# A change to a kernel

A Trainium2 kernel in raw Bass. Each change is traced through the code before it is run; then its result is given, and at the end why.

## The inputs

The reference program's inputs, by name, type and shape:

~~~text
L0_attn_x: float32 [2, 1024, 512]
L0_attn_wq: float32 [512, 512]
L0_attn_wk: float32 [512, 512]
L0_attn_wv: float32 [512, 512]
L0_attn_wo: float32 [512, 512]
L0_ffn_W_base: float32 [512, 512]
L0_ffn_b_base: float32 [512]
L0_ffn_W_router: float32 [8, 512]
L0_ffn_A_stack: float32 [8, 16, 512]
L0_ffn_B_stack: float32 [8, 512, 16]
~~~

## The kernel

This version passes the check below. Parts that the changes do not touch are left out, as marked.

~~~python
from contextlib import ExitStack
import numpy as np
import concourse.bass as bass
from concourse import mybir
F32 = mybir.dt.float32
F32R = mybir.dt.float32r
BF16 = mybir.dt.bfloat16
U32 = mybir.dt.uint32
ACT = mybir.ActivationFunctionType
ALU = mybir.AluOpType
AX = mybir.AxisListType
P = 128
B, S, D = 2, 1024, 512
H, HD = 32, 16
E, R = 8, 16
ER = E * R
KT = D // P
CHUNK = 512
CHUNKS = S // CHUNK
TPC = CHUNK // P
NCH = B * CHUNKS
QH = 4
NG = H // QH
ROUNDS = B * NG
GW = QH * HD
TT = S // P
PARTS = 3
SLOTS = 6
KROWS = SLOTS * HD
MROWS = KROWS + 2
THETA = 10000.0
EPS = 1e-5
SCALE = float(HD) ** -0.5
LORA_SCALE = 32.0 / R
MASKED = -1e30
RING = 3
# ... lines 37 to 44 stand in the diff
        width = (i + 1) * P
        for part, w in enumerate([min(width, CHUNK)] + ([width - CHUNK] if width > CHUNK else [])):
            per = min(QH, CHUNK // w)
# ... lines 48 to 51 left out
def preln_block(nc, x, wq, wk, wv, wo, w_base, b_base, w_router, a_stack, b_stack, cos_t, sin_t, consts, out):
    tasks = max_tasks()
    NT = len(tasks)
    units = [(1, j) for j in range(TT)] + [(0, j) for j in range(TPC)]
    NU = len(units)
    assert NU % RING == 0 and NT % 2 == 0 and ROUNDS % RING == 1
    last_of = {1: TT - 1, 0: TPC - 1}
    width = [CHUNK - max(0, j - c * TPC) * P for c, j in units]
# ... lines 60 to 68 stand in the diff
            if f == LATE + 2:
                here.append("M1")
        if piece == (3, 2):
            here.append("R")
        given = upto
        extras[piece] = here
    extras["end"] = ["M0"]
    order = [e for here in extras.values() for e in here]
    turn_of = {e: k for k, e in enumerate(e for e in order if e != "R")}
# ... lines 78 to 83 stand in the diff
            return ctx.enter_context(nc.sbuf_tensor(name, shape, dt))
        def sem(name):
            return ctx.enter_context(nc.semaphore(name))
        v_all = sb("v_all", [P, TT, ROUNDS * GW])
# ... lines 88 to 91 left out
        wo_hl = sb("wo_hl", [P, 2, KT, D], F32R)
# ... lines 93 to 95 left out
        bias = sb("bias", [P, D])
# ... lines 97 to 101 left out
        ident = cst[:, 0:P]
        iota = cst[:, 3 * P:3 * P + E]
        KB = 256
        def slicer(tensor):
            return lambda at, n: tensor[:, int(at * KB):int((at + n) * KB)]
        with ExitStack() as stage:
            def own(name, shape, dt=F32):
                return stage.enter_context(nc.sbuf_tensor(name, shape, dt))
            w_hl = own("w_hl", [P, 2, 3, KT, D], F32R)
            xT_hl = own("xT_hl", [P, 2, 2, KT, CHUNK], F32R)
            region = slicer(own("arena1", [P, 44 * KB]))
        xin = region(0, 8).rearrange("p (t d) -> p t d", t=TPC)
        cs = region(8, 8).rearrange("p (w n) -> p w n", w=2)
        qf, ro, sw, r1 = (region(16 + 4 * k, 4).rearrange("p (s n) -> p s n", s=2) for k in range(4))
# ... lines 116 to 134 stand in the diff
            xnT_hl = stage.enter_context(nc.sbuf_tensor("xnT_hl", [P, FLIGHT, 2, KT, P], F32R))
            hT_hl = stage.enter_context(nc.sbuf_tensor("hT_hl", [P, FLIGHT, 2, P], F32R))
            region = slicer(stage.enter_context(nc.sbuf_tensor("arena3", [P, 17 * KB], F32)))
# ... lines 138 to 140 left out
        ps = ctx.enter_context(nc.psum_tensor("ps", [P, 8, 512], F32))
        outs = nc.dram_tensor("outs", [ROUNDS, QH, 2 * HD, S], F32).ap()
        recs = nc.dram_tensor("recs", [ROUNDS, QH, S], F32).ap()
        pieces = nc.dram_tensor("pieces", [2, PARTS, ROUNDS, QH, HD, S], BF16).ap()
        stats = small[:, 0:24].rearrange("p (t n) -> p t n", t=4)
        mv = small[:, 24:32].rearrange("p (t n) -> p t n", t=4)
        veps = small[:, 32:36]
        rstd = small[:, 36:40]
        mhalf = small[:, 40:44]
# ... lines 150 to 155 left out
        w0 = small[:, 132:136]
        w1 = small[:, 136:140]
        comb0 = small[:, 144:176].rearrange("p (u n) -> p u n", u=4)
# ... lines 159 to 169 stand in the diff
        carried = sem("carried")
        stats_done, eps_added = sem("stats_done"), sem("eps_added")
        m1_ready, rc_ready = sem("m1_ready"), sem("rc_ready")
        dve_step = sem("dve_step")
        tp_ready, xT_ready = sem("tp_ready"), sem("xT_ready")
        qk_ready, qf_ready = sem("qk_ready"), sem("qf_ready")
        v_ready, v_copied = sem("v_ready"), sem("v_copied")
# ... lines 177 to 183 stand in the diff
        bank_filled, bank_emptied = sem("bank_filled"), sem("bank_emptied")
        late_reduced, nm_ready = sem("late_reduced"), sem("nm_ready")
        k_scores, exp_done, pv_done = sem("k_scores"), sem("exp_done"), sem("pv_done")
        o_copied, ot_stored = sem("o_copied"), [sem(f"ot_stored{c}") for c in range(CHUNKS)]
        dens_loaded, rec_ready, rec_stored = sem("dens_loaded"), sem("rec_ready"), sem("rec_stored")
        att_loaded, rcb_loaded = ([sem(f"{n}_loaded{v}") for v in range(2)] for n in ("att", "rcb"))
        divided = sem("divided")
        xr_loaded, tiles_there = sem("xr_loaded"), sem("tiles_there")
        ath_ready, atl_ready, wo_ready = sem("ath_ready"), sem("atl_ready"), sem("wo_ready")
        x1_ready, aggr3, eps3, rstd3, xn3 = (sem(n) for n in ("x1_ready", "aggr3", "eps3", "rstd3", "xn3"))
        xnT_ready, xnh_ready, xnl_ready, ar_ready = (sem(n) for n in ("xnT_ready", "xnh_ready", "xnl_ready", "ar_ready"))
        x1b_ready, gap_ready, ex_ready, h_ready = (sem(n) for n in ("x1b_ready", "gap_ready", "ex_ready", "h_ready"))
# ... lines 196 to 202 stand in the diff
        PV_DONE = RING + ROUNDS * NU
        PERIOD = 2 * RING
        LOOPED = (ROUNDS - 1 - RING) // PERIOD * PERIOD
        assert LOOPED == 2 * PERIOD
        def tile_of(n):
            return n % NG // 2 * B + n // NG
        def looped_tile(i, u):
# ... lines 210 to 216 stand in the diff
                return RING_BANK + turn(n, e) % BANKS
            return RING_BANK + (FIRST_TURNS + s * TURNS + turn_of[e]) % BANKS
        def all_steps(eng, step, after={}):
# ... lines 220 to 225 left out
                    step(i * FLIGHT + FLIGHT + u, u)
            for t in range(TILES - FLIGHT, TILES + 2):
                step(t, t % FLIGHT)
# ... lines 229 to 235 stand in the diff
                return wb_hl[:, :, g], bank
            if g == KT:
                return ar_hl[:, :, :, 0:ER], bank.rearrange("p (k n) -> p k n", k=KT)
            if g == KT + 1:
                return ar_hl[:, :, :, ER:ER + E], bank[:, 0:KT * E].rearrange("p (k n) -> p k n", k=KT)
            return bt_hl[:], bank
        def alone(eng):
            eng.sem_inc(carried, 1)
        block = ctx.enter_context(nc.Block())
        xrows = x.rearrange("b (c t p) d -> (b c) p t d", c=CHUNKS, p=P)
        @block.sync
        def _(sp):
            for done in (*stored, *y_stored):
# ... lines 249 to 282 stand in the diff
                        src = pieces[qk, part].rearrange("n h d t -> d n h t")[:, bass.ds(n, 1)].rearrange("d n h t -> d (n h) t")
# ... lines 284 to 289 stand in the diff
                    sp.dma_start(qs[KROWS + a:KROWS + a + 1, s, c].rearrange("p h (i t) -> p (h i) t", t=P),
                                 mrow[0:QH * TPC, c, a, :]).then_inc(rows_loaded[c], 16)
            def store_outputs(n, cc):
# ... lines 293 to 295 left out
                dst = outs[bass.ds(n, 1), :, :, c * CHUNK:(c + 1) * CHUNK].rearrange("n h r q -> (n h r) q")
# ... lines 297 to 318 left out
            def sp_round(n, u, tile, load=True):
# ... lines 320 to 323 left out
                load_outputs(n, tile, u % 2)
                if load:
# ... lines 326 to 335 stand in the diff
            for n in range(LOOPED, ROUNDS - 1):
                sp_round(n, n % PERIOD, tile_of(n), n + RING < ROUNDS)
                if n == ROUNDS - RING:
                    sp.wait_ge(vs_ready, ROUNDS)
                    sp.dma_start(xrf.rearrange("p (t d) -> p t d", d=D), x.rearrange("b (j p) d -> p (b j) d", p=P)).then_inc(
# ... lines 341 to 355 left out
        def _(pool):
            nc.gpsimd.memset(mhalf, -0.5).then_inc(half_ready, 1)
            pool.sem_inc(p3_ready, 2)
# ... lines 359 to 394 stand in the diff
                nc.gpsimd.tensor_copy(vs[:, s, :, :, 0:HD], src).then_inc(vs_ready, 1)
            def divide(n, tile, half):
# ... lines 397 to 402 left out
            def pool_round(n, u, tile, gather=True):
                if gather:
                    pool.wait_ge(pv_done, RING + NU * (n + 1))
                    pool.wait_ge(divided, n + 2)
                    gather_v(n + RING, u % RING)
                pool.wait_ge(vs_ready, n + RING + 1 if gather else ROUNDS)
# ... lines 409 to 414 stand in the diff
            for n in range(LOOPED, ROUNDS - 1):
                pool_round(n, n % PERIOD, tile_of(n), n + RING < ROUNDS)
# ... lines 417 to 436 left out
            pool.wait_ge(divided, 2 + ROUNDS - 1)
            pool.sem_inc(tiles_there, TILES - TT)
            low_att(0, 0)
            pool.sem_inc(x1b_ready, FLIGHT)
            all_steps(pool, pool_step, {1: divide_last})
# ... lines 442 to 479 stand in the diff
                for hp in range(2):
                    act.wait_ge(k_scores, 2 * NU * n + 2 * u + hp + 1)
                    if hp == 0:
                        act.wait_ge(pv_done, NU * n + u + 1)
                    nc.scalar.activation(pr[:, slot, 2 * hp:2 * hp + 2, 0:w], ps[:, KS_BANK + 2 * hp:KS_BANK + 2 * hp + 2, 0:w],
                                         ACT.Exp, scale=SCALE).then_inc(exp_done, 1)
            def copy_output(n, cc, done):
                act.wait_ge(pv_done, RING + NU * n + done)
# ... lines 488 to 503 stand in the diff
            act_round(ROUNDS - 1)
            def act_step(t, u):
# ... lines 506 to 522 left out
        def _(dve):
            steps = [0]
            def link(ins, base):
# ... lines 526 to 586 stand in the diff
                dve.wait_ge(bank_filled, turn(n, e) + 1)
                src = ps[:, ring_bank(n, s, e), 0:per * w].rearrange("p (h n) -> p h n", h=per)
                if i < TPC:
                    nc.vector.tensor_reduce(nm[:, 0, h:h + per, i], src, AX.X, ALU.max, negate=True).then_inc(bank_emptied, 1)
                else:
                    nc.vector.tensor_reduce(mxp[:, h:h + per, i - TPC, part], src, AX.X, ALU.max).then_inc(bank_emptied, 1)
                    if e == LATE - 1:
                        dve.wait_ge(bank_emptied, BANKS + turn(n, e) + 1)
                        nc.vector.tensor_reduce(nm[:, 1], mxp[:], AX.X, ALU.max, negate=True).then_inc(nm_ready, 1)
            def split_rows(n, s, e, m):
                c = ("M0", "M1").index(e)
                dve.wait_ge(bank_filled, turn(n, e) + 1)
                if not (isinstance(m, int) and m == 0):
                    dve.wait_ge(rows_loaded[c], m * 32)
                rows = ps[0:QH * TPC, ring_bank(n, s, e), 0:P]
                nc.vector.tensor_copy(mrow[0:QH * TPC, c, 0], rows).then_inc(m1_ready, 1)
                dve.wait_ge(m1_ready, 2 * m + 2 - c)
                nc.vector.tensor_tensor(mrow[0:QH * TPC, c, 1], rows, mrow[0:QH * TPC, c, 0], ALU.subtract).then_inc(
                    bank_emptied, 1)
            def reciprocals(n):
# ... lines 607 to 614 stand in the diff
                    for e in order:
                        if e in ("M1", "M0"):
                            split_rows(n, u, e, n + 1)
# ... lines 618 to 689 left out
        def _(pe):
            mm, tr = nc.tensor.matmul, nc.tensor.transpose
            pe.wait_ge(consts_loaded, 16)
            def three_products(out_ap, stationary, moving, first, last_of_group):
# ... lines 694 to 734 stand in the diff
                        last = tr(bank[:, o * P:(o + 1) * P], wb_st[:, o, g * P:(g + 1) * P], ident)
                    elif g == KT:
                        last = tr(bank[:, o * P:(o + 1) * P], a_st[:, o * P:(o + 1) * P], ident)
                    elif g == KT + 1:
                        last = tr(bank[:, o * E:(o + 1) * E], r_st[:, o * P:(o + 1) * P], cst[0:E, 0:E])
# ... lines 740 to 747 stand in the diff
                pe.wait_ge(bank_emptied, turn(n, e) + 1)
                if e in ("M1", "M0"):
                    c = ("M0", "M1").index(e)
                    if c == 1:
                        pe.wait_ge(nm_ready, n + 2)
                    else:
                        pe.wait_ge(bank_emptied, BANKS + turn(n, NT - 1) + 1)
                    last = tr(ps[0:QH * TPC, bank, 0:P], nm[:, c].rearrange("p h i -> p (h i)"), ident)
                else:
                    i, part, h0, per, w = tasks[e]
                    v = (s + 1) % RING
                    diagonal = part * CHUNK + w == (i + 1) * P
                    for h in range(per):
                        o = ps[:, bank, h * w:(h + 1) * w]
                        last = mm(o, qs[0:KROWS, v, i // TPC, h0 + h, i % TPC * P:(i % TPC + 1) * P],
                                  ks[0:KROWS, v, h0 + h, part * CHUNK:part * CHUNK + w], start=True, stop=not diagonal)
                        if diagonal:
                            last = mm(o[:, w - P:w], ident_b[:], mask_q[:], start=False, stop=True)
                last.then_inc(bank_filled, 1)
# ... lines 767 to 790 left out
            def first_scores(n, s):
                pe.wait_ge(rows_loaded[1], 32 * n + 32)
                for hp in range(2):
                    key_scores(n, s, 0, hp)
            def pe_round(n, s, following=True):
# ... lines 796 to 801 stand in the diff
                    for k in range(3):
                        if k < 2:
                            key_scores(n, s, u, k)
                        else:
                            times_v(n, s, u - 1)
# ... lines 807 to 821 stand in the diff
                    pe_round(i * RING + u, u)
            pe_round(ROUNDS - 1, 0, False)
            pe.wait_ge(bank_emptied, MAXIMA_DONE)
# ... lines 825 to 865 left out
    cos_t = np.ascontiguousarray(np.cos(angle).T[pair]).astype(np.float32)
    sin_t = np.ascontiguousarray(np.sin(angle).T[pair] * sign[:, None]).astype(np.float32)
    consts = np.zeros((P, 3 * P + E), np.float32)
    consts[:, 0:P] = np.eye(P)
    row, col = np.arange(P)[:, None], np.arange(P)[None, :]
# ... lines 871 to 874 left out
def kernel(**inputs):
# ... lines 876 to 880 left out
    args = [nc.dram_tensor(n, a.shape, mybir.dt.from_np(a.dtype), kind="ExternalInput").ap() for n, a in arrays.items()]
    args.append(nc.dram_tensor("out", (B, S, D), F32, kind="ExternalOutput").ap())
# ... lines 883 to 885 left out
~~~

## The check

Each version is built for the chip and then run in the instruction-level simulator with its race detector on. The run must end, and the outputs must be finite and agree with the reference within bounds. A version can fail by a data race, a semaphore race, a deadlock, NaN or inf, wrong values, a read of memory that it has not written, or a refusal by the build. The simulator fills memory that was never written with NaN and refuses most reads of bytes that still belong to an earlier tile. The race detector takes semaphore waits and drains, with what follows from them, as order. Queue order serves between TensorE's matmuls and transposes, except in the row-tile case below; on another engine it does not order a compute instruction's write after an earlier compute instruction's read, whatever the distance. It also counts as data races, when nothing orders them, two engines on one PSUM bank and 32-partition quadrant, reads included; two matmuls from different row tiles of one tiling mode into one bank and quadrant; and two Pool instructions in which different Q7 cores both read or both write the same 16 partitions, the cores being counted from each operand's start partition. A wait on an engine's compute instruction covers its earlier compute instructions. Most reads of SBUF or PSUM bytes last written under another tensor's name are refused, padding included.

## Change 1, to the kernel above

~~~diff
--- before.py
+++ after.py
@@ -37,8 +37,10 @@
 FLIGHT = 2
 PC = 4
 TILES = B * TT
+K_WEIGHTS, V_WEIGHTS = 1, 3
+STATS_AT = 3
 WEIGHT_TURNS = KT + 3
-STAGED = 16 * (5 + KT)
+STAGED = 16 * (4 + KT)
 def max_tasks():
     tasks = []
     for i in [*range(TPC, TT), *range(TPC)]:
@@ -60,9 +62,10 @@
     pieces_of_work = [(u, k) for u in range(1, NU) for k in range(3)]
     spans = [width[u] if k < 2 else width[u - 1] for u, k in pieces_of_work]
     LATE = sum(t[0] >= TPC for t in tasks)
-    extras, turn_of, given = {}, {}, 0
+    FIRST = 2
+    extras, given = {"begin": [*range(FIRST)]}, FIRST
     for k, piece in enumerate(pieces_of_work):
-        upto = NT * sum(spans[:k + 1]) // sum(spans)
+        upto = max(given, NT * sum(spans[:k + 1]) // sum(spans))
         here = []
         for f in range(given, upto):
             here.append(f)
@@ -78,6 +81,17 @@
     TURNS = len(turn_of)
     FIRST_TURNS = NT + 2
     BANKS = 3
+    between = [("V", 0), ("V", 1), 0, 1, 2, 3, ("V", 2), 4, 5, 6, 7, 8, ("V", 3)]
+    late_turns = [("W", g) for g in range(WEIGHT_TURNS)]
+    for f in range(9, NT):
+        between.append(f)
+        if f % 4 == 0 and late_turns:
+            between.append(late_turns.pop(0))
+        if f == LATE + 2:
+            between.append("M1")
+    between.append("M0")
+    assert not late_turns
+    ring_order = [e for e in between if not isinstance(e, tuple)]
     assert given == NT and RING % BANKS == 0
     with ExitStack() as ctx:
         def sb(name, shape, dt=F32):
@@ -116,19 +130,19 @@
         pc = region(32, 12).bitcast(BF16).rearrange("p (s a n) -> p s a n", s=PC, a=PARTS)
         w_raw = v_all[:].rearrange("p t n -> p (t n)")[:, 0:3 * KT * D].rearrange("p (w k n) -> p w k n", w=3, k=KT)
         wb_st = region(0, 8).rearrange("p (o n) -> p o n", o=KT)
-        wo_st = region(16, 8).rearrange("p (k n) -> p k n", k=KT)
-        a_st = region(24, 2)
-        b_st = region(26, 2).rearrange("p (o e r) -> p o e r", o=KT, e=E)
-        r_st = region(28, 2)[0:E]
-        att = sb("att", [P, KT * B, S])
         with ExitStack() as stage:
-            region = slicer(stage.enter_context(nc.sbuf_tensor("arena2", [P, 92 * KB], F32)))
+            region = slicer(stage.enter_context(nc.sbuf_tensor("arena2", [P, 124 * KB], F32)))
         qs = region(0, 24).bitcast(BF16).rearrange("p (s c h n) -> p s c h n", s=RING, c=CHUNKS, h=QH)
         ks = region(24, 24).bitcast(BF16).rearrange("p (s h n) -> p s h n", s=RING, h=QH)
         pr = region(48, 24).rearrange("p (s h n) -> p s h n", s=RING, h=QH)
         vs = region(72, 12).rearrange("p (s j h d) -> p s j h d", s=RING, j=TT, h=QH)
         ot = region(84, 4).rearrange("p (c n) -> p c n", c=2)
         rcb = region(88, 4)
+        att = region(92, 32).rearrange("p (k n) -> p k n", k=KT * B)
+        wo_st = region(8, 8).rearrange("p (k n) -> p k n", k=KT)
+        a_st = region(32, 2)
+        b_st = region(34, 2).rearrange("p (o e r) -> p o e r", o=KT, e=E)
+        r_st = region(36, 2)[0:E]
         with ExitStack() as stage:
             stage.enter_context(nc.sbuf_tensor("last_slot", [P, 8 * KB], F32))
             at_hl = stage.enter_context(nc.sbuf_tensor("at_hl", [P, FLIGHT, 2, KT, P], F32R))
@@ -159,11 +173,11 @@
         comb = small[:, 176:208].rearrange("p (u n) -> p u n", u=4)
         lg = small[:, 208:240].rearrange("p (u n) -> p u n", u=4)
         comb1 = small[:, 240:272].rearrange("p (u n) -> p u n", u=4)
-        consts_loaded, staged = sem("consts_loaded"), sem("staged")
+        consts_loaded, staged_wb, staged = sem("consts_loaded"), sem("staged_wb"), sem("staged")
         weights_loaded = [sem(f"weights_loaded{w}") for w in range(3)]
         wh_ready, wl_ready, wl_ready_pool = sem("wh_ready"), sem("wl_ready"), sem("wl_ready_pool")
         xh_ready, wth_ready, tr_high = sem("xh_ready"), sem("wth_ready"), sem("tr_high")
-        tables_loaded = sem("tables_loaded")
+        tables_loaded = [sem(f"tables_loaded{c}") for c in range(CHUNKS)]
         x_loaded = sem("x_loaded")
         consts_ready, half_ready = sem("consts_ready"), sem("half_ready")
         aggr_done, rstd_ready, xn_ready = sem("aggr_done"), sem("rstd_ready"), sem("xn_ready")
@@ -177,7 +191,7 @@
         t1_ready, ro_ready, p1_ready, r1_ready, p2_ready, p3_ready = (
             sem(n) for n in ("t1_ready", "ro_ready", "p1_ready", "r1_ready", "p2_ready", "p3_ready"))
         stored = [sem(f"stored{s}") for s in range(PC)]
-        wt_ready, wt_copied = sem("wt_ready"), sem("wt_copied")
+        wt_ready, wt_copied, wo_low = sem("wt_ready"), sem("wt_copied"), sem("wo_low")
         ones_set, vs_ready = sem("ones_set"), sem("vs_ready")
         stack_loaded = [sem(f"stack_loaded{s}") for s in range(RING)]
         rows_loaded = [sem(f"rows_loaded{c}") for c in range(CHUNKS)]
@@ -196,7 +210,9 @@
         hT_ready, hh_ready, hl_ready = sem("hT_ready"), sem("hh_ready"), sem("hl_ready")
         y_psum, y_read = sem("y_psum"), sem("y_read")
         y_stored = [sem(f"y_stored{u}") for u in range(FLIGHT)]
-        TP, QK, VP = (0, 1), (2, 3, 4, 5), (6, 7)
+        TP, QK = (0, 1), (2, 3, 4, 5)
+        def v_bank(k, t):
+            return 2 if k == NCH - 1 and t == TPC - 1 else (7, 6)[t % 2]
         KS_BANK, RING_BANK, O_BANK = 0, 4, 7
         BASE, WO_BANK, XT_BANK, HT_BANK, AR_BANK = 0, 2, 4, 5, 6
         MAXIMA_DONE = BANKS + FIRST_TURNS + (ROUNDS - 1) * TURNS
@@ -210,7 +226,7 @@
             return i * (tile_of(PERIOD + u) - tile_of(u)) + tile_of(u)
         def turn(n, e):
             if isinstance(n, int) and n == -1:
-                return e if e in range(NT) else NT + ("M1", "M0").index(e)
+                return ring_order.index(e)
             return n * TURNS + (FIRST_TURNS + turn_of[e])
         def ring_bank(n, s, e):
             if isinstance(n, int):
@@ -229,7 +245,7 @@
         def has(t, ahead):
             return not isinstance(t, int) or 0 <= t + ahead < TILES
         def att_tile(t):
-            return att[:].rearrange("p (k b) n -> p k (b n)", b=B)[:, :, bass.ds(t * P, P)]
+            return att.rearrange("p (k b) n -> p k (b n)", b=B)[:, :, bass.ds(t * P, P)]
         def weight_turn(g):
             bank = ps[:, TP[g % 2]]
             if g < KT:
@@ -249,34 +265,15 @@
                 sp.sem_inc(done, 16)
             for done in ot_stored:
                 sp.sem_inc(done, 16)
+            sp.dma_start(xin, xrows[0]).then_inc(x_loaded, 16)
             sp.dma_start(cst[:], consts).then_inc(consts_loaded, 16)
-            sp.dma_start(xin, xrows[0]).then_inc(x_loaded, 16)
             for w, src in enumerate((wq, wk, wv)):
                 sp.dma_start(w_raw[:, w], src.rearrange("(k p) n -> p k n", p=P)).then_inc(weights_loaded[w], 16)
                 if w == 0:
-                    sp.dma_start(cs[:, 0], cos_t).then_inc(tables_loaded, 16)
-                    sp.dma_start(cs[:, 1], sin_t).then_inc(tables_loaded, 16)
-            for k in range(NCH):
-                b, c = k // CHUNKS, k % CHUNKS
-                for m in range(2 * KT):
-                    t = 2 * KT * k + m
-                    sp.wait_ge(p3_ready, 2 + t + 1)
-                    dst = pieces[m // KT].rearrange("a n h d t -> (n h d) a t")
-                    row = b * NG * GW + (m % KT) * P
-                    sp.dma_start(dst[row:row + P, :, c * CHUNK:(c + 1) * CHUNK], pc[:, t % PC]).then_inc(stored[t % PC], 16)
-                    if m == 0 and k + 1 < NCH:
-                        sp.wait_ge(tp_ready, TPC * (k + 1))
-                        sp.dma_start(xin, xrows[k + 1]).then_inc(x_loaded, 16)
-            sp.dma_start(wb_st, w_base.rearrange("(o p) n -> p o n", p=P)).then_inc(staged, 16)
-            sp.dma_start(a_st, a_stack.rearrange("e r n -> (e r) n")).then_inc(staged, 16)
-            sp.dma_start(r_st, w_router).then_inc(staged, 16)
-            for o in range(KT):
-                sp.dma_start(b_st[:, o], b_stack[:, o * P:(o + 1) * P, :].rearrange("e p r -> p e r")).then_inc(staged, 16)
-            sp.dma_start(wo_st, wo.rearrange("(k p) n -> p k n", p=P)).then_inc(staged, 16)
-            sp.dma_start(bias[:], b_base.partition_broadcast(P)).then_inc(staged, 16)
-            for s in range(PC):
-                sp.wait_ge(stored[s], 16 * (1 + NCH * 2 * KT // PC))
-            sp.wait_ge(v_copied, 2 + TPC * NCH)
+                    sp.dma_start(cs[:, 0, 0:CHUNK], cos_t[:, 0:CHUNK]).then_inc(tables_loaded[0], 16)
+                    sp.dma_start(cs[:, 1, 0:CHUNK], sin_t[:, 0:CHUNK]).then_inc(tables_loaded[0], 16)
+            sp.dma_start(cs[:, 0, CHUNK:S], cos_t[:, CHUNK:S]).then_inc(tables_loaded[1], 16)
+            sp.dma_start(cs[:, 1, CHUNK:S], sin_t[:, CHUNK:S]).then_inc(tables_loaded[1], 16)
             def load_round(n, s):
                 for qk, dst, use in ((0, qs, (0, 0, 0, 1, 1, 2)), (1, ks, (0, 1, 2, 0, 1, 0))):
                     for slot, part in enumerate(use):
@@ -284,6 +281,29 @@
                         if qk == 0:
                             src = src.rearrange("d h (c t) -> d c h t", c=CHUNKS)
                         sp.dma_start(dst[HD * slot:HD * (slot + 1), s], src).then_inc(stack_loaded[s], 16)
+            for k in range(NCH):
+                b, c = k // CHUNKS, k % CHUNKS
+                for m in range(2 * KT):
+                    t = 2 * KT * k + m
+                    if k == NCH - 1 and m == 2 * KT - 2:
+                        sp.wait_ge(qk_ready, NCH * 2 * KT)
+                        load_round(0, 0)
+                    sp.wait_ge(p3_ready, 2 + t + 1)
+                    dst = pieces[m // KT].rearrange("a n h d t -> (n h d) a t")
+                    row = b * NG * GW + (m % KT) * P
+                    sp.dma_start(dst[row:row + P, :, c * CHUNK:(c + 1) * CHUNK], pc[:, t % PC]).then_inc(stored[t % PC], 16)
+                    if m == 0:
+                        sp.wait_ge(tp_ready, TPC * (k + 1))
+                        if k + 1 < NCH:
+                            sp.dma_start(xin, xrows[k + 1]).then_inc(x_loaded, 16)
+                        else:
+                            sp.dma_start(wb_st, w_base.rearrange("(o p) n -> p o n", p=P)).then_inc(staged_wb, 16)
+            sp.dma_start(a_st, a_stack.rearrange("e r n -> (e r) n")).then_inc(staged, 16)
+            sp.dma_start(r_st, w_router).then_inc(staged, 16)
+            for o in range(KT):
+                sp.dma_start(b_st[:, o], b_stack[:, o * P:(o + 1) * P, :].rearrange("e p r -> p e r")).then_inc(staged, 16)
+            sp.dma_start(wo_st, wo.rearrange("(k p) n -> p k n", p=P)).then_inc(staged, 16)
+            sp.dma_start(bias[:], b_base.partition_broadcast(P)).then_inc(staged, 16)
             def load_rows(n, s, c):
                 sp.wait_ge(bank_emptied, BANKS + turn(n - 1, ("M0", "M1")[c]) + 1)
                 for a in range(2):
@@ -326,10 +346,16 @@
                     sp.wait_ge(pv_done, RING + NU * (n + 1))
                     load_round(n + RING, u % RING)
                 spread_reciprocals(n, u % 2)
-            for n in range(RING):
-                load_round(n, n)
+            for s in range(PC):
+                sp.wait_ge(stored[s], 16 * (1 + NCH * 2 * KT // PC))
+            sp.wait_ge(v_copied, 2 + TPC * NCH)
+            sp.wait_ge(wt_copied, WEIGHT_TURNS)
+            sp.wait_ge(wo_low, 1)
+            load_round(1, 1)
             for c in (1, 0):
                 load_rows(0, 0, c)
+            for n in range(2, RING):
+                load_round(n, n)
             with sp.Fori(0, LOOPED // PERIOD) as i:
                 for u in range(PERIOD):
                     sp_round(i * PERIOD + u, u, looped_tile(i, u))
@@ -359,36 +385,42 @@
             nc.gpsimd.memset(rc[:], 1.0).then_inc(dens_loaded, 16)
             pool.sem_inc(divided, 2)
             pool.wait_ge(half_ready, 1)
-            for w in (1, 2):
+            def low_weights(w):
                 pool.wait_ge(wh_ready, w + 1)
                 nc.gpsimd.tensor_tensor(w_hl[:, 1, w], w_raw[:, w], w_hl[:, 0, w].bitcast(F32), ALU.subtract).then_inc(
                     wl_ready_pool, 1)
-            pool.wait_ge(tables_loaded, 32)
-            with pool.Fori(0, B) as b:
-                for c in range(CHUNKS):
-                    k = b * CHUNKS + c
-                    pool.wait_ge(aggr_done, k + 1)
-                    alone(pool)
-                    nc.gpsimd.tensor_scalar(veps, mv[:, :, 1], EPS, 1.0, ALU.add, ALU.mult).then_inc(eps_added, 1)
-                    pool.wait_ge(eps_added, k + 1)
-                    nc.gpsimd.tensor_tensor(rstd, veps, mhalf, ALU.pow).then_inc(rstd_ready, 1)
-                    for m in range(2 * KT + 2):
-                        t = k * 2 * KT + m
-                        if m < 2 * KT:
-                            pool.wait_ge(qf_ready, t + 1)
-                            pool.wait_ge(r1_ready, t + 1)
-                            nc.gpsimd.tensor_tensor(ro[:, m % 2], qf[:, m % 2], cs[:, 0, c * CHUNK:(c + 1) * CHUNK],
-                                                    ALU.mult).then_inc(t1_ready, 1)
-                        if m >= 2:
-                            pool.wait_ge(p2_ready, t - 1)
-                            v = (m - 2) % PC
-                            nc.gpsimd.tensor_tensor(pc[:, v, 2], r1[:, m % 2], pc[:, v, 1], ALU.subtract).then_inc(p3_ready, 1)
+            def rstd_of(k):
+                pool.wait_ge(aggr_done, k + 1)
+                nc.gpsimd.tensor_scalar(veps, mv[:, :, 1], EPS, 1.0, ALU.add, ALU.mult).then_inc(eps_added, 1)
+                pool.wait_ge(eps_added, k + 1)
+                nc.gpsimd.tensor_tensor(rstd, veps, mhalf, ALU.pow).then_inc(rstd_ready, 1)
+            rstd_of(0)
+            for k in range(NCH):
+                c = k % CHUNKS
+                pool.wait_ge(tables_loaded[c], 32)
+                for m in range(2 * KT + 2):
+                    t = k * 2 * KT + m
+                    if m < 2 * KT:
+                        pool.wait_ge(qf_ready, t + 1)
+                        pool.wait_ge(r1_ready, t + 1)
+                        nc.gpsimd.tensor_tensor(ro[:, m % 2], qf[:, m % 2], cs[:, 0, c * CHUNK:(c + 1) * CHUNK],
+                                                ALU.mult).then_inc(t1_ready, 1)
+                    if m >= 2:
+                        pool.wait_ge(p2_ready, t - 1)
+                        v = (m - 2) % PC
+                        nc.gpsimd.tensor_tensor(pc[:, v, 2], r1[:, m % 2], pc[:, v, 1], ALU.subtract).then_inc(p3_ready, 1)
+                    if k == 0 and m in (K_WEIGHTS, V_WEIGHTS):
+                        low_weights(1 if m == K_WEIGHTS else 2)
+                    if m == STATS_AT and k + 1 < NCH:
+                        rstd_of(k + 1)
+            pool.wait_ge(qk_ready, NCH * 2 * KT)
+            pool.wait_ge(p3_ready, 2 + NCH * 2 * KT)
+            nc.gpsimd.memset(ks[KROWS:MROWS, 0], 1.0).then_inc(ones_set, 1)
+            pool.wait_ge(ones_set, 1)
+            pool.wait_ge(wth_ready, 2)
+            nc.gpsimd.tensor_tensor(wo_hl[:, 1], wo_st, wo_hl[:, 0].bitcast(F32), ALU.subtract).then_inc(wo_low, 1)
+            pool.wait_ge(wt_copied, KT)
             pool.wait_ge(v_copied, 2 + TPC * NCH)
-            pool.wait_ge(wt_copied, WEIGHT_TURNS + 1)
-            for s in range(PC):
-                pool.wait_ge(stored[s], 16 * (1 + NCH * 2 * KT // PC))
-            nc.gpsimd.memset(ks[KROWS:MROWS], 1.0).then_inc(ones_set, 1)
-            pool.wait_ge(ones_set, 1)
             nc.gpsimd.memset(vs[:, :, :, :, HD:2 * HD], 1.0).then_inc(ones_set, 1)
             def gather_v(n, s):
                 src = v_all[:, :, bass.ds(n * GW, GW)].rearrange("p j (h d) -> p j h d", h=QH)
@@ -409,6 +441,10 @@
                 divide(n, tile, u % 2)
             for n in range(RING):
                 gather_v(n, n)
+            pool.wait_ge(vs_ready, RING)
+            pool.wait_ge(wt_copied, WEIGHT_TURNS)
+            nc.gpsimd.memset(ks[KROWS:MROWS, 1:RING], 1.0).then_inc(ones_set, 1)
+            pool.wait_ge(ones_set, 3)
             with pool.Fori(0, LOOPED // PERIOD) as i:
                 for u in range(PERIOD):
                     pool_round(i * PERIOD + u, u, looped_tile(i, u))
@@ -442,38 +478,58 @@
         @block.scalar
         def _(act):
             act.sem_inc(v_copied, 2)
-            for w in range(3):
+            def high_weights(w):
                 act.wait_ge(weights_loaded[w], 16)
                 nc.scalar.copy(w_hl[:, 0, w], w_raw[:, w]).then_inc(wh_ready, 1)
-            with act.Fori(0, B) as b:
-                for c in range(CHUNKS):
-                    k = b * CHUNKS + c
-                    for t in range(TPC):
-                        act.wait_ge(tp_ready, k * TPC + t + 1)
-                        nc.scalar.copy(xT_hl[:, c, 0, :, t * P:(t + 1) * P],
-                                       ps[:, TP[t % 2]].rearrange("p (k n) -> p k n", k=KT)).then_inc(xh_ready, 1)
-                    for m in range(2 * KT + 2):
-                        t = k * 2 * KT + m
-                        if m < 2 * KT:
-                            act.wait_ge(qk_ready, t + 1)
-                            nc.scalar.copy(qf[:, m % 2], ps[:, QK[m % 4]]).then_inc(qf_ready, 1)
-                        if 1 <= m <= 2 * KT:
-                            v = (m - 1) % PC
-                            act.wait_ge(ro_ready, t)
-                            act.wait_ge(stored[v], 16 + 16 * (k * (2 * KT // PC) + (m - 1) // PC))
-                            nc.scalar.copy(pc[:, v, 0], ro[:, (m - 1) % 2]).then_inc(p1_ready, 1)
-                        if m >= 2:
-                            act.wait_ge(r1_ready, t + 1)
-                            nc.scalar.copy(pc[:, (m - 2) % PC, 1], r1[:, m % 2]).then_inc(p2_ready, 1)
-                    for t in range(TPC):
-                        act.wait_ge(v_ready, k * TPC + t + 1)
-                        nc.scalar.copy(v_all[:, c * TPC + t, bass.ds(b * D, D)], ps[:, VP[t % 2]]).then_inc(v_copied, 1)
-            act.wait_ge(staged, STAGED)
-            nc.scalar.copy(wo_hl[:, 0], wo_st).then_inc(wth_ready, 1)
-            for g in range(WEIGHT_TURNS):
-                act.wait_ge(wt_ready, g + 1)
-                dst, src = weight_turn(g)
-                nc.scalar.copy(dst[:, 0], src).then_inc(wth_ready, 1)
+            def high_x(k, t):
+                act.wait_ge(tp_ready, k * TPC + t + 1)
+                nc.scalar.copy(xT_hl[:, k % 2, 0, :, t * P:(t + 1) * P],
+                               ps[:, TP[t % 2]].rearrange("p (k n) -> p k n", k=KT)).then_inc(xh_ready, 1)
+            def copy_v(k, t):
+                act.wait_ge(v_ready, k * TPC + t + 1)
+                nc.scalar.copy(v_all[:, k % CHUNKS * TPC + t, k // CHUNKS * D:(k // CHUNKS + 1) * D], ps[:, v_bank(k, t)]).then_inc(
+                    v_copied, 1)
+            high_weights(0)
+            for t in range(TPC):
+                high_x(0, t)
+            for k in range(NCH):
+                for m in range(2 * KT + 2):
+                    t = k * 2 * KT + m
+                    if m < 2 * KT:
+                        act.wait_ge(qk_ready, t + 1)
+                        nc.scalar.copy(qf[:, m % 2], ps[:, QK[m % 4]]).then_inc(qf_ready, 1)
+                    if 1 <= m <= 2 * KT:
+                        v = (m - 1) % PC
+                        act.wait_ge(ro_ready, t)
+                        act.wait_ge(stored[v], 16 + 16 * (k * (2 * KT // PC) + (m - 1) // PC))
+                        nc.scalar.copy(pc[:, v, 0], ro[:, (m - 1) % 2]).then_inc(p1_ready, 1)
+                    if m >= 2:
+                        act.wait_ge(r1_ready, t + 1)
+                        nc.scalar.copy(pc[:, (m - 2) % PC, 1], r1[:, m % 2]).then_inc(p2_ready, 1)
+                    if k == 0 and m in (K_WEIGHTS, V_WEIGHTS):
+                        high_weights(1 if m == K_WEIGHTS else 2)
+                if k + 1 < NCH:
+                    copy_v(k, 0)
+                    copy_v(k, 1)
+                    high_x(k + 1, 0)
+                    high_x(k + 1, 1)
+                    copy_v(k, 2)
+                    high_x(k + 1, 2)
+                    high_x(k + 1, 3)
+                    copy_v(k, 3)
+            for e in between:
+                if e in range(NT) or e in ("M1", "M0"):
+                    continue
+                kind, g = e
+                if kind == "V":
+                    copy_v(NCH - 1, g)
+                else:
+                    act.wait_ge(wt_ready, g + 1)
+                    dst, src = weight_turn(g)
+                    nc.scalar.copy(dst[:, 0], src).then_inc(wth_ready, 1)
+                if e == ("W", 0):
+                    act.wait_ge(staged, STAGED)
+                    nc.scalar.copy(wo_hl[:, 0], wo_st).then_inc(wth_ready, 1)
             def exps(n, u, slot):
                 c, j = units[u]
                 w = CHUNK - max(0, j - c * TPC) * P
@@ -488,16 +544,19 @@
                 act.wait_ge(ot_stored[cc], 16 * (n + 1))
                 nc.scalar.copy(ot[:, cc], ps[:, O_BANK]).then_inc(o_copied, 1)
             def act_round(n):
-                for u in range(NU):
+                for u in range(1, NU):
                     exps(n, u, u % RING)
                     if u == TT:
                         copy_output(n, 0, TT)
+                if not (isinstance(n, int) and n == ROUNDS - 1):
+                    exps(n + 1, 0, 0)
                 copy_output(n, 1, NU)
             def high_att(t, u):
                 act.wait_ge(tiles_there, t + 1)
                 nc.scalar.copy(at_hl[:, u, 0], att_tile(t)).then_inc(ath_ready, 1)
             act.sem_inc(exp_done, 2)
             act.sem_inc(o_copied, 1)
+            exps(0, 0, 0)
             with act.Fori(0, (ROUNDS - 1) // RING) as i:
                 for u in range(RING):
                     act_round(i * RING + u)
@@ -526,61 +585,62 @@
                 steps[0] += 1
                 ins.then_inc(dve_step, 1)
                 dve.wait_ge(dve_step, base + steps[0])
+            dve.sem_inc(r1_ready, 2)
+            swap = [l ^ 1 for l in range(32)]
+            def moments_of(k):
+                dve.wait_ge(x_loaded, 16 * (k + 1))
+                for t in range(TPC):
+                    nc.vector.bn_stats(stats[:, t], xin[:, t]).then_inc(stats_done, 1)
+                for t in range(TPC):
+                    dve.wait_ge(stats_done, k * TPC + t + 1)
+                    last = nc.vector.bn_aggr(mv[:, t], stats[:, t])
+                last.then_inc(aggr_done, 1)
+            def normal_of(k):
+                dve.wait_ge(rstd_ready, k + 1)
+                for t in range(TPC):
+                    nc.vector.tensor_scalar(xin[:, t], xin[:, t], mv[:, t, 0:1], rstd[:, t:t + 1],
+                                            ALU.subtract, ALU.mult).then_inc(xn_ready, 1)
+            def low_x(k):
+                for t in range(TPC):
+                    dve.wait_ge(xh_ready, k * TPC + t + 1)
+                    cols = slice(t * P, (t + 1) * P)
+                    nc.vector.tensor_tensor(xT_hl[:, k % 2, 1, :, cols], ps[:, TP[t % 2]].rearrange("p (k n) -> p k n", k=KT),
+                                            xT_hl[:, k % 2, 0, :, cols].bitcast(F32), ALU.subtract).then_inc(xT_ready, 1)
+            moments_of(0)
             dve.wait_ge(consts_loaded, 16)
             nc.vector.tensor_copy(ident_b[:], ident)
             nc.vector.tensor_copy(mask_q[:], cst[:, P:2 * P])
             nc.vector.tensor_copy(mask_k[:], cst[:, 2 * P:3 * P]).then_inc(consts_ready, 1)
+            normal_of(0)
             dve.wait_ge(wh_ready, 1)
             nc.vector.tensor_tensor(w_hl[:, 1, 0], w_raw[:, 0], w_hl[:, 0, 0].bitcast(F32), ALU.subtract).then_inc(wl_ready, 1)
-            dve.wait_ge(tables_loaded, 32)
-            dve.sem_inc(r1_ready, 2)
-            swap = [l ^ 1 for l in range(32)]
-            per1 = 2 * (2 * KT)
-            with dve.Fori(0, B) as b:
-                for c in range(CHUNKS):
-                    k = b * CHUNKS + c
-                    dve.wait_ge(x_loaded, 16 * (k + 1))
-                    for t in range(TPC):
-                        nc.vector.bn_stats(stats[:, t], xin[:, t]).then_inc(stats_done, 1)
-                    for t in range(TPC):
-                        dve.wait_ge(stats_done, k * TPC + t + 1)
-                        alone(dve)
-                        last = nc.vector.bn_aggr(mv[:, t], stats[:, t])
-                    last.then_inc(aggr_done, 1)
-                    dve.wait_ge(rstd_ready, k + 1)
-                    for t in range(TPC):
-                        nc.vector.tensor_scalar(xin[:, t], xin[:, t], mv[:, t, 0:1], rstd[:, t:t + 1],
-                                                ALU.subtract, ALU.mult).then_inc(xn_ready, 1)
-                    for t in range(TPC):
-                        dve.wait_ge(xh_ready, k * TPC + t + 1)
-                        cols = slice(t * P, (t + 1) * P)
-                        nc.vector.tensor_tensor(xT_hl[:, c, 1, :, cols], ps[:, TP[t % 2]].rearrange("p (k n) -> p k n", k=KT),
-                                                xT_hl[:, c, 0, :, cols].bitcast(F32), ALU.subtract).then_inc(xT_ready, 1)
-                    for m in range(2 * KT + 1):
-                        t = k * 2 * KT + m
-                        s = m % 2
-                        if m < 2 * KT:
-                            dve.wait_ge(qf_ready, t + 1)
-                            alone(dve)
-                            link(nc.vector.stream_shuffle(sw[:, s], qf[:, s], swap), b * CHUNKS * per1)
-                            link(nc.vector.tensor_tensor(sw[:, s], sw[:, s], cs[:, 1, c * CHUNK:(c + 1) * CHUNK], ALU.mult),
-                                 b * CHUNKS * per1)
-                            dve.wait_ge(t1_ready, t + 1)
-                            nc.vector.tensor_tensor(ro[:, s], ro[:, s], sw[:, s], ALU.add).then_inc(ro_ready, 1)
-                        if m >= 1:
-                            v = (m - 1) % 2
-                            dve.wait_ge(p1_ready, t)
-                            dve.wait_ge(p3_ready, t)
-                            nc.vector.tensor_tensor(r1[:, v], ro[:, v], pc[:, (m - 1) % PC, 0], ALU.subtract).then_inc(r1_ready, 1)
-            assert steps[0] == CHUNKS * per1
+            low_x(0)
+            for k in range(NCH):
+                c = k % CHUNKS
+                dve.wait_ge(tables_loaded[c], 32)
+                for m in range(2 * KT + 1):
+                    t = k * 2 * KT + m
+                    s = m % 2
+                    if m < 2 * KT:
+                        dve.wait_ge(qf_ready, t + 1)
+                        link(nc.vector.stream_shuffle(sw[:, s], qf[:, s], swap), 0)
+                        link(nc.vector.tensor_tensor(sw[:, s], sw[:, s], cs[:, 1, c * CHUNK:(c + 1) * CHUNK], ALU.mult), 0)
+                        dve.wait_ge(t1_ready, t + 1)
+                        nc.vector.tensor_tensor(ro[:, s], ro[:, s], sw[:, s], ALU.add).then_inc(ro_ready, 1)
+                    if m >= 1:
+                        v = (m - 1) % 2
+                        dve.wait_ge(p1_ready, t)
+                        dve.wait_ge(p3_ready, t)
+                        nc.vector.tensor_tensor(r1[:, v], ro[:, v], pc[:, (m - 1) % PC, 0], ALU.subtract).then_inc(r1_ready, 1)
+                    if k + 1 < NCH and m == STATS_AT:
+                        moments_of(k + 1)
+                    if k + 1 < NCH and m == STATS_AT + 1:
+                        normal_of(k + 1)
+                if k + 1 < NCH:
+                    low_x(k + 1)
+            base2 = steps[0]
             steps[0] = 0
-            base2 = NCH * per1
-            dve.wait_ge(wth_ready, 1)
-            nc.vector.tensor_tensor(wo_hl[:, 1], wo_st, wo_hl[:, 0].bitcast(F32), ALU.subtract).then_inc(wt_copied, 1)
-            for g in range(WEIGHT_TURNS):
-                dve.wait_ge(wth_ready, g + 2)
-                dst, src = weight_turn(g)
-                nc.vector.tensor_tensor(dst[:, 1], src, dst[:, 0].bitcast(F32), ALU.subtract).then_inc(wt_copied, 1)
+            dve.sem_inc(bank_emptied, BANKS)
             dve.sem_inc(bank_emptied, BANKS)
             def maximum(n, s, e):
                 i, part, h, per, w = tasks[e]
@@ -607,8 +667,16 @@
                 dve.wait_ge(dens_loaded, 16 * (n + 2))
                 alone(dve)
                 nc.vector.reciprocal(rc[:], rc[:]).then_inc(rec_ready, 1)
-            for e in [*range(NT), "M1", "M0"]:
-                split_rows(-1, -1, e, 0) if e in ("M1", "M0") else maximum(-1, -1, e)
+            for e in between:
+                if e in ("M1", "M0"):
+                    split_rows(-1, -1, e, 0)
+                elif e in range(NT):
+                    maximum(-1, -1, e)
+                elif e[0] == "W":
+                    g = e[1]
+                    dve.wait_ge(wth_ready, g + 1 + (g > 0))
+                    dst, src = weight_turn(g)
+                    nc.vector.tensor_tensor(dst[:, 1], src, dst[:, 0].bitcast(F32), ALU.subtract).then_inc(wt_copied, 1)
             with dve.Fori(0, (ROUNDS - 1) // RING) as i:
                 for u in range(RING):
                     n = i * RING + u
@@ -694,41 +762,53 @@
                 for p, (a, b) in enumerate(((0, 0), (0, 1), (1, 0))):
                     done = mm(out_ap, stationary(a), moving(b), start=first and p == 0, stop=last_of_group and p == 2)
                 return done
-            with pe.Fori(0, B) as b:
-                for c in range(CHUNKS):
-                    k = b * CHUNKS + c
-                    for t in range(TPC):
-                        pe.wait_ge(xn_ready, k * TPC + t + 1)
-                        if t >= 2:
-                            pe.wait_ge(xT_ready, k * TPC + t - 1)
-                        for kt in range(KT):
-                            last = tr(ps[:, TP[t % 2], kt * P:(kt + 1) * P], xin[:, t, kt * P:(kt + 1) * P], ident)
-                        last.then_inc(tp_ready, 1)
-                    pe.wait_ge(xT_ready, k * TPC + TPC)
-                    for m in range(2 * KT):
-                        if m == 0:
-                            pe.wait_ge(wl_ready, 1)
-                        if m == KT:
-                            pe.wait_ge(wl_ready_pool, 1)
-                        if m >= 4:
-                            pe.wait_ge(qf_ready, k * 2 * KT + m - 3)
-                        for kt in range(KT):
-                            last = three_products(ps[:, QK[m % 4]],
-                                                  lambda a: w_hl[:, a, m // KT, kt, (m % KT) * P:(m % KT + 1) * P],
-                                                  lambda a: xT_hl[:, c, a, kt], kt == 0, kt == KT - 1)
-                        last.then_inc(qk_ready, 1)
+            def transpose_x(k, t):
+                pe.wait_ge(xn_ready, k * TPC + t + 1)
+                if k * TPC + t >= 2:
+                    pe.wait_ge(xT_ready, k * TPC + t - 1)
+                for kt in range(KT):
+                    last = tr(ps[:, TP[t % 2], kt * P:(kt + 1) * P], xin[:, t, kt * P:(kt + 1) * P], ident)
+                last.then_inc(tp_ready, 1)
+            def project_v(k, t):
+                pe.wait_ge(v_copied, k * TPC + t + 1)
+                for kt in range(KT):
+                    last = three_products(ps[:, v_bank(k, t)], lambda a: xT_hl[:, k % 2, a, kt, t * P:(t + 1) * P],
+                                          lambda a: w_hl[:, a, 2, kt], kt == 0, kt == KT - 1)
+                last.then_inc(v_ready, 1)
+            for t in range(TPC):
+                transpose_x(0, t)
+            for k in range(NCH):
+                pe.wait_ge(xT_ready, k * TPC + TPC)
+                for m in range(2 * KT):
+                    if k == 0 and m == 0:
+                        pe.wait_ge(wl_ready, 1)
+                    if k == 0 and m == KT:
+                        pe.wait_ge(wl_ready_pool, 1)
+                    if k > 0 or m >= 4:
+                        pe.wait_ge(qf_ready, k * 2 * KT + m - 3)
+                    for kt in range(KT):
+                        last = three_products(ps[:, QK[m % 4]],
+                                              lambda a: w_hl[:, a, m // KT, kt, (m % KT) * P:(m % KT + 1) * P],
+                                              lambda a: xT_hl[:, k % 2, a, kt], kt == 0, kt == KT - 1)
+                    last.then_inc(qk_ready, 1)
+                if k == 0:
                     pe.wait_ge(wl_ready_pool, 2)
-                    for t in range(TPC):
-                        pe.wait_ge(v_copied, k * TPC + t + 1)
-                        for kt in range(KT):
-                            last = three_products(ps[:, VP[t % 2]], lambda a: xT_hl[:, c, a, kt, t * P:(t + 1) * P],
-                                                  lambda a: w_hl[:, a, 2, kt], kt == 0, kt == KT - 1)
-                        last.then_inc(v_ready, 1)
-                    pe.wait_ge(qf_ready, k * 2 * KT + 2 * KT)
-            pe.wait_ge(staged, STAGED)
-            for g in range(WEIGHT_TURNS):
+                if k + 1 < NCH:
+                    project_v(k, 0)
+                    project_v(k, 1)
+                    transpose_x(k + 1, 0)
+                    transpose_x(k + 1, 1)
+                    project_v(k, 2)
+                    transpose_x(k + 1, 2)
+                    transpose_x(k + 1, 3)
+                    project_v(k, 3)
+            def transpose_weights(g):
+                if g == 0:
+                    pe.wait_ge(staged_wb, 16)
+                if g == KT:
+                    pe.wait_ge(staged, STAGED)
                 if g >= 2:
-                    pe.wait_ge(wt_copied, g)
+                    pe.wait_ge(wt_copied, g - 1)
                 bank = ps[:, TP[g % 2]]
                 for o in range(KT):
                     if g < KT:
@@ -740,8 +820,6 @@
                     else:
                         last = tr(bank[:, o * P:(o + 1) * P], b_st[:, o].rearrange("p e r -> p (e r)"), ident)
                 last.then_inc(wt_ready, 1)
-            pe.wait_ge(wt_copied, WEIGHT_TURNS + 1)
-            pe.wait_ge(v_copied, 2 + NCH * TPC)
             pe.wait_ge(consts_ready, 1)
             def extra(n, s, e):
                 bank = ring_bank(n, s, e)
@@ -796,6 +874,9 @@
                 if following:
                     loads = 16 * 2 * SLOTS
                     pe.wait_ge(stack_loaded[(s + 1) % RING], (n - s) * (loads // RING) + loads * (1 + (s == RING - 1)))
+                if following:
+                    for e in extras["begin"]:
+                        extra(n, s, e)
                 for u in range(1, NU):
                     if u == TT:
                         pe.wait_ge(rows_loaded[0], 32 * n + 32)
@@ -807,15 +888,27 @@
                         for e in extras[u, k]:
                             if following and e != "R":
                                 extra(n, s, e)
+                if following:
+                    pe.wait_ge(ones_set, 3)
+                    first_scores(n + 1, (s + 1) % RING)
                 times_v(n, s, NU - 1)
                 if following:
-                    first_scores(n + 1, (s + 1) % RING)
                     extra(n, s, "M0")
             pe.sem_inc(pv_done, RING)
-            pe.wait_ge(stack_loaded[0], 16 * 2 * SLOTS)
-            for e in [*range(NT), "M1", "M0"]:
-                extra(-1, -1, e)
-            pe.wait_ge(ones_set, 2)
+            for e in between:
+                if e in range(NT) or e in ("M1", "M0"):
+                    if e == 0:
+                        pe.wait_ge(stack_loaded[0], 16 * 2 * SLOTS)
+                        pe.wait_ge(qf_ready, NCH * 2 * KT)
+                        pe.wait_ge(v_copied, NCH * TPC)
+                    extra(-1, -1, e)
+                elif e[0] == "V":
+                    project_v(NCH - 1, e[1])
+                else:
+                    transpose_weights(e[1])
+            pe.wait_ge(ones_set, 1)
+            pe.wait_ge(wt_copied, WEIGHT_TURNS)
+            pe.wait_ge(v_copied, 2 + NCH * TPC)
             first_scores(0, 0)
             with pe.Fori(0, (ROUNDS - 1) // RING) as i:
                 for u in range(RING):
~~~

### Trace

1. The diff in order.
   - Constants: `STAGED = 16 * (4 + KT)`, `K_WEIGHTS`, `V_WEIGHTS`, `STATS_AT`.
   - Extras: two tasks move into `extras["begin"]`. New `between` mixes V projections, maxima and weight turns.
   - Space: `arena2` grows from 92 to 124 KB units. `att`, `wo_st`, `a_st`, `b_st` and `r_st` move into it.
   - Semaphores: `staged_wb`, `wo_low`, per-chunk `tables_loaded`.
   - Banks: `v_bank` replaces `VP`. `turn(-1, e)` now uses `ring_order`.
   - SP: x first, split tables, early `load_round(0, 0)`, early `wb_st`, later final waits.
   - Pool: unrolled chunks, `rstd_of` early, split ones memsets, `wo_hl` low half.
   - Act: unrolled, interleaved copies, `exps` of the next round's unit 0 early.
   - DVE: unrolled, moments ahead, a new `dve.sem_inc(bank_emptied, BANKS)` above the existing one, and maxima through `between`.
   - PE: unrolled, `between` order, `first_scores` before the last `times_v`.

2. Space and overlays. The first stage is `w_hl` 2·3·4·512·4 = 48 KiB, `xT_hl` 32 KiB and `arena1` 44 KiB, so 124 KiB. The new `arena2` is 124 KiB as well, and the separate 32 KiB `att` is gone, so the peak falls. With stages starting at one base, `w_hl` is 0-48, `xT_hl` 48-80 and `arena1` 80-124. `wo_st` at 8-16 is qs slot 1 and covers `w_hl[:, 0, 1]`. `a_st`, `b_st` and `r_st` at 32-38 are in ks slot 1 and cover `w_hl[:, 1, 1]`. Slot 0 of qs and ks covers only the wq halves. Neither touches w=2, which the late V projections still read.

3. Is `load_round(0, 0)` too early? SP waits `qk_ready` 32 = NCH·2·KT, so every reader of the wq and wk halves has finished. The DRAM pieces of round 0 come from t = 0, 4, 8 and 12. SP has passed `p3_ready` for t = 29, which follows Act's `stored[v]` waits. The store for t=12 used slot 0, whose count was waited for before t=16 refilled it. That closes the DRAM read.

4. Staging. After the loop SP issues a, r, four b, wo and bias: 8 DMAs, 128 = `STAGED`. `wb_st` over `xin` waits `tp_ready` 16, the last read of `xin`. `vs` spans 72-84 and covers the start of `wb_st`, but Pool waits `wt_copied` KT = 4, so g = 0..3 are finished, and `v_copied` 18 closes `xT_hl`. `load_round(1, 1)` waits `wt_copied` 7 and `wo_low` 1, which cover the staged readers.

5. Counts of `between`. The late tiles i = 4..7 give 16 + 1 + 2 + 4 + 4 = 27 tasks and i = 0..3 give 11, so NT = 38 and LATE = 27. Multiples of 4 in 9..37 are 12, 16, 20, 24, 28, 32, 36: seven, which equals `WEIGHT_TURNS`, so the assertion holds. M1 follows f = 29. `ring_order` has 40 entries, equal to `FIRST_TURNS`.

6. PSUM of the last V projections. Banks are 7, 6, 7 and 2. `project_v(3, 0)` waits `v_copied` 13, which is (2, 2) copied, the same bank 7. Before task 0, PE waits `qf_ready` 32 (banks 2-5 are free) and `v_copied` 16, which is (3, 1) copied, so bank 6 is free for the ring. `first_scores(0, 0)` waits `v_copied` 18 and `wt_copied` 7, covering banks 2, 0 and 1. These close.

7. Moments ahead. `moments_of(k+1)` overwrites `mv` while `normal_of(k)` read it earlier. DVE has since waited `xh_ready` of chunk k, which follows `tp_ready` and `xn_ready` of those same reads. Pool's `rstd` write waits `aggr_done` k+2, a later DVE instruction. That also closes.

8. The ring's empty-bank credit. PE in `extra` does `pe.wait_ge(bank_emptied, turn(n, e) + 1)` and writes bank `RING_BANK + turn % 3`. Turn 0 needs 1, turn 2 needs 3, turn 3 needs 4. With an initial credit of 3, value 4 means that turn 0's reduction has completed. That is why every completion wait is written `BANKS + turn + 1` and `MAXIMA_DONE` starts at `BANKS`.

9. How much credit is given now? After `steps[0] = 0` the new version has two consecutive lines `dve.sem_inc(bank_emptied, BANKS)`: one added, one context. Could the removed block have held another that this replaces? Its lines are the `wo_hl` subtraction and the weight loop, which increment `wt_copied` only. So the old total was 3 and the new one is 6. The V projections take nothing from `bank_emptied`, and neither do the weight turns, so nothing consumes the extra 3.

10. First trips with 6. Turns 0, 1 and 2 write banks 4, 5 and 6. Turn 3 writes bank 4 again and waits for 4, while the semaphore holds 6 before any reduction. DVE's `maximum(-1, -1, 0)` reads bank 4 after `bank_filled` 1 only. Between PE's turns 0 and 3 no other wait exists: `between` puts 0, 1, 2, 3 adjacent, and the waits before task 0 concern `stack_loaded`, `qf_ready` and `v_copied`, none of which follows the reduction of turn 0. Nothing orders PE's write of bank 4 after DVE's read of bank 4, quadrants 0-3.

11. Middle and last trips. Turn 20 needs 21, which 6 plus 15 reductions give (turns 0..14), although the bank's last user is turn 17. In general PE may run six turns ahead over three banks. SP's `load_rows` waits `BANKS + turn + 1`, which is now met three reductions early, so `mrow` may be read before `split_rows` writes it. DVE's wait before `nm[:, 1]` is early in the same way. All waits are `>=`, so surplus causes no hang.

12. Could another order save it? The Trainium skill's PSUM page says that PE writing and VectorE reading the same bank and quadrant collide unless a semaphore separates them, and the checker counts that as a data race. Queue order on PE concerns TensorE alone. Both increments come from DVE itself, so the wait is not ambiguous between engines; it is merely worth too little.

13. Remaining places. `ones_set` reaches 3 by three Pool memsets, each separated by a wait, and PE waits 1 and then 3. Pool's last memset of ks slots 1 and 2 follows `wt_copied` 7. No cycle appears among `between` on PE, Act and DVE, since they follow the same list.

14. Forecast. The overlays, staging counts and V banks hold. The doubled credit is met at turn 3 of the very first maxima, before any output exists, and on every schedule it leaves PE's write of bank 4 unordered against DVE's reduction. Wrong maxima would be a later consequence. The forecast is a data race on a PSUM bank.

Verdict before the run: it fails with a data race (chance of passing: 3 in 100).

### Result

The version failed with a data race.

~~~text
PsumBankConflict: PSUM bank conflict (core 0): DVE READ(ps) and the earlier PE WRITE(ps) both use PSUM bank 4, partitions 0-31, and nothing orders them: the earlier instruction is PE instruction #620 and engine DVE is only synchronized with PE instructions through #617.
Prior Instruction I-4615 :  PE Matmult wait:S[bank_emptied]>=4 out=[dt.float32@ps_set+2048:[[4096, 128], [1, 512]]] in=[dt.bfloat16@arena2_set+15360:[[63488, 96], [1, 512]], dt.bfloat16@arena2_set+3584:[[63488, 96], [1, 128]]] start_tensor_calc=True stop_tensor_calc=True tile_size=(128, 128) tile_position=(0, 0)  update:S[bank_filled]++1
Current Instruction I-2890 : DVE TensorReduce wait:S[bank_filled]>=1 out=[dt.float32@mxp_set:[[32, 128], [8, 1]]] in=[dt.float32@ps_set+2048:[[4096, 128], [512, 1], [1, 512]]] op=AluOpType.max axis=AxisListType.X  update:S[bank_emptied]++1
~~~

## Trying a fix

Steps 8 to 10 found this fault. The PE Matmult waiting for `bank_emptied` >= 4 (#620) is turn 3 on bank 4; the DVE TensorReduce waiting for `bank_filled` >= 1 is turn 0's maximum, synchronized only through #617. The repair is one credit of `BANKS`, so the added duplicate goes.

~~~diff
--- before.py
+++ after.py
@@ -642,5 +642,4 @@
             steps[0] = 0
             dve.sem_inc(bank_emptied, BANKS)
-            dve.sem_inc(bank_emptied, BANKS)
             def maximum(n, s, e):
                 i, part, h, per, w = tasks[e]
~~~

With a credit of 3, the value 4 needs turn 0's reduction, so turn 3 follows the read of bank 4. The same holds for every later turn, for `load_rows` and for the wait before `nm[:, 1]`. The total stays within `MAXIMA_DONE`, which counts `BANKS` once. A smaller credit could expose a deadlock in the early `first_scores`, whose row loads partly rest on left-out SP lines, but the printed counts and overlays close. A pass is expected. Chance of passing: 88 in 100.

The patched version passed the check.

The pass confirms that the credit was the fault and that the overlays, banks and early loads of steps 2 to 7 and 13 raise no second one in the simulator; the patched version was not run on a chip. The patch cures the fault and gives up nothing of the change. The forecast's doubt about `first_scores` was a guess at left-out SP lines. No other printed place repeats the slip.

## Why change 1 failed

The deciding rule comes from the check: two engines on one PSUM bank and quadrant need an order, and PE's queue gives none against DVE. Before the change, the single `dve.sem_inc(bank_emptied, BANKS)` gave it, because every wait for `BANKS + turn + 1` or `turn + 1` was written for a credit of 3.

A chip could be harmed too: the Trainium skill's PSUM page says that a TensorE write and a VectorE read on one bank and quadrant at once raise `PSUM_COLLISION` and mostly give the reader wrong data. Even without a same-cycle collision, turn 3 could overwrite scores before their maximum is taken (not run).

The trace in hindsight. Steps 8 to 10 decided it, and they hold.

Step 2 is wrong to say that the peak falls. The old `att` was allocated after the first stage had closed, so the old second stage held 32 + 92 = 124 KiB, the same as the new `arena2` and as the first stage. The peak of these stages is unchanged, and the verdict does not rest on it. Recounted: NT = 38, `STAGED` = 128, and turn 20 is released by 6 + 15 reductions although its bank was last used by turn 17.

The early `load_rows` and `nm` waits in step 11 come from the same surplus; the patched version keeps those waits with a credit of 3. Its pass also settles, for the simulator, the overlays, the V banks, the moments ahead and the absence of a deadlock (steps 2 to 7 and 13). Step 5's task count leans partly on left-out lines of `max_tasks`.

To carry over. When a change moves or rewrites the setup of a ring guarded by a counting semaphore, add up every initial increment and compare the sum with the credit that the waits assume, here the number of banks, then test the first turn that reuses a bank.
